# A change to a kernel

A Trainium2 kernel in Tile for eight cores. Each change is traced through the code before it is run; then its result is given, and at the end why.

## The inputs

From the reference program:

~~~python
kernel_name = 'mk_prb_d1_jaxref_r2_f980ef'
~~~

The reference program's inputs, by name, type and shape, before any split over the cores:

~~~text
L0_attn_x: bfloat16 [4, 2048, 512]
L0_attn_W_in: bfloat16 [2048, 512]
L0_attn_conv_w: bfloat16 [1024, 1, 4]
L0_attn_conv_b: bfloat16 [1024]
L0_attn_W_B: bfloat16 [64, 1024]
L0_attn_W_C: bfloat16 [1024, 64]
L0_attn_D_param: bfloat16 [1024]
L0_attn_W_out: bfloat16 [512, 1024]
L0_attn_ln_gamma: bfloat16 [512]
L0_attn_ln_beta: bfloat16 [512]
L0_ffn_gate_w: bfloat16 [8, 512]
L0_ffn_ln_gamma: bfloat16 [512]
L0_ffn_ln_beta: bfloat16 [512]
L0_ffn_fc1s: bfloat16 [8, 2048, 512]
L0_ffn_b1s: bfloat16 [8, 2048]
L0_ffn_fc2s: bfloat16 [8, 512, 2048]
L0_ffn_b2s: bfloat16 [8, 512]
~~~

## The kernel

This version passes the check below.

~~~python
import numpy as np
import ml_dtypes
import concourse.bass as bass
import concourse.tile as tile
from concourse.libnrt import PhysicalAddress, get_dma_mask_from_physical, logical_to_physical_core_id
from concourse import mybir
F32 = mybir.dt.float32
BF16 = mybir.dt.bfloat16
I32 = mybir.dt.int32
U32 = mybir.dt.uint32
ALU = mybir.AluOpType
ACTF = mybir.ActivationFunctionType
AXES = ("core_a", "core_b", "hbm")
GROUP = [list(range(8))]
def input_shard_spec():
    return {
        "L0_ffn_fc1s": (AXES, None, None),
        "L0_ffn_b1s": (AXES, None),
        "L0_ffn_fc2s": (AXES, None, None),
        "L0_ffn_b2s": (AXES, None),
    }
def kernel(tc, ins, outs):
    nc = tc.nc
    x = ins["L0_attn_x"]
    xf = x[:, :, :].flatten_outer_dims()
    out = outs[0][:, :, :].flatten_outer_dims()
    W_in, W_out = ins["L0_attn_W_in"], ins["L0_attn_W_out"]
    W_B, W_C = ins["L0_attn_W_B"], ins["L0_attn_W_C"]
    pid = nc.partition_id()
    P = 128
    pp = np.arange(P)
    tab = {}
    cols = []
    def add(name, a):
        tab[name] = (sum(c.shape[1] for c in cols), a.shape[1])
        cols.append(a.astype(np.float32))
    add("ones", np.ones((P, P)))
    add("tri", (pp[:, None] < pp[None, :]) * 1.0)
    add("ident", np.eye(P))
    add("G", ((pp[:, None] // 8) == np.arange(16)[None, :]) * 1.0)
    NPASS = 7
    add("kstep", np.stack([(pp // 8 + 1) * 16.0 ** -(i + 1) for i in range(NPASS)], 1))
    add("p64", pp[:, None] * 64)
    add("ip1", pp[:, None] + 1 + 128 * np.arange(8)[None, :])
    add("ccol", np.tile(np.arange(64)[None, :], (P, 1)))
    add("mhalf", np.full((P, 8), -0.5))
    cst_np = np.concatenate(cols, 1)
    cst_d = nc.inline_tensor(cst_np, name="cst_tab")
    iota_d = nc.inline_tensor(np.arange(1024, dtype=np.float32)[None, :], name="iota_tab")
    idb_d = nc.inline_tensor(np.eye(P).astype(ml_dtypes.bfloat16), name="idb_tab")
    dec_d = nc.inline_tensor(
        np.tile((0.95 ** np.arange(1, 1025, dtype=np.float64))[None, :], (64, 1)).astype(np.float32), name="dec_tab")
    odd_d = nc.inline_tensor(
        np.tile((np.arange(8) % 2)[:, None], (1, P)).astype(np.float32), name="odd_tab")
    v_all = nc.dram_tensor("v_all", [8192], F32)
    h_all = nc.dram_tensor("h_all", [8, 64], F32)
    CW = (128,) * 4
    CO = (0, 128, 256, 384)
    dense = [nc.dram_tensor(f"dense{i}", [8192, w], BF16) for i, w in enumerate(CW)]
    from contextlib import ExitStack
    with ExitStack() as ctx:
        cp = ctx.enter_context(tc.sbuf_pool(name="const", bufs=1))
        wp = ctx.enter_context(tc.sbuf_pool(name="work", bufs=2))
        ps_t = ctx.enter_context(tc.psum_pool(name="ps_t", bufs=2))
        ps_m = ctx.enter_context(tc.psum_pool(name="ps_m", bufs=4))
        ps_s = ctx.enter_context(tc.psum_pool(name="ps_s", bufs=2))
        warm = cp.tile([1, 2], F32, name="warm")
        nc.vector.memset(warm[:], 0.0)
        nc.scalar.activation(out=warm[:], in_=warm[:], func=ACTF.Silu)
        xo = cp.tile([P, 8, 512], BF16, name="xo")
        xsrc = xf[bass.ds(pid * 1024, 1024), :].rearrange("(p j) d -> p j d", p=P)
        idb = cp.tile([P, P], BF16, name="idb")
        nc.sync.dma_start(out=idb[:], in_=idb_d[:, :])
        wwk = cp.tile([P, 2048], BF16, name="wwk", tag="m4")
        win = wwk[:, 0:1024].rearrange("p (t d) -> p t d", t=2)
        nc.sync.dma_start(out=win, in_=W_in[bass.ds(pid * 256, 256), :].rearrange("(t p) d -> p t d", p=P))
        gw = cp.tile([8, 512], BF16, name="gw")
        nc.sync.dma_start(out=gw[:], in_=ins["L0_ffn_gate_w"][:, :])
        for h in range(2):
            nc.sync.dma_start(out=xo[:, h * 4:h * 4 + 4, :], in_=xsrc[:, h * 4:h * 4 + 4, :])
        cst = cp.tile([P, cst_np.shape[1]], F32, name="cst")
        nc.sync.dma_start(out=cst[:], in_=cst_d[:, :])
        def C(name):
            a, n = tab[name]
            return cst[:, a:a + n]
        halo = cp.tile([3, 512], BF16, name="halo")
        nc.sync.dma_start(out=halo[:], in_=xf[bass.ds((pid // 2) * 2048 + 1021, 3), :])
        odd = cp.tile([P, 1], F32, name="odd")
        nc.sync.dma_start(out=odd[:], in_=odd_d[bass.ds(pid, 1), :].rearrange("a p -> p a"))
        wO = cp.tile([P, 4, P], BF16, name="wO")
        nc.sync.dma_start(out=wO[:], in_=W_out[:, bass.ds(pid * 128, 128)].rearrange("(t p) c -> p t c", p=P))
        prm = cp.tile([40, P], BF16, name="prm")
        nc.sync.dma_start(out=prm[0:8, :], in_=ins["L0_attn_conv_b"][:].rearrange("(a p) -> a p", p=P))
        nc.sync.dma_start(out=prm[8:16, :], in_=ins["L0_attn_D_param"][:].rearrange("(a p) -> a p", p=P))
        nc.sync.dma_start(out=prm[16:32, :], in_=ins["L0_ffn_b1s"][:, :].rearrange("o (a p) -> (o a) p", p=P))
        nc.sync.dma_start(out=prm[32:36, :], in_=ins["L0_ffn_ln_gamma"][:].rearrange("(a p) -> a p", p=P))
        nc.sync.dma_start(out=prm[36:40, :], in_=ins["L0_ffn_ln_beta"][:].rearrange("(a p) -> a p", p=P))
        cwr = cp.tile([8, P, 4], BF16, name="cwr")
        nc.sync.dma_start(out=cwr[:], in_=ins["L0_attn_conv_w"][:, :, :].rearrange("(a p) o k -> a p (o k)", p=P))
        b2r = cp.tile([P, 512], BF16, name="b2r")
        nc.gpsimd.memset(b2r[:], 0.0)
        nc.sync.dma_start(out=b2r[0:1, :], in_=ins["L0_ffn_b2s"][:, :])
        bcw = cp.tile([P, 4096], BF16, name="bcw", tag="cl3")
        wB = bcw[0:64, 0:1024]
        nc.sync.dma_start(out=wB, in_=W_B[:, :])
        wC = bcw[:, 1024:1536].rearrange("p (t s) -> p t s", s=64)
        nc.sync.dma_start(out=wC, in_=W_C[:, :].rearrange("(t p) s -> p t s", p=P))
        lgb = cp.tile([P, 2, 512], BF16, name="lgb")
        nc.sync.dma_start(out=lgb[:, 0, :], in_=ins["L0_attn_ln_gamma"][:].partition_broadcast(P))
        nc.sync.dma_start(out=lgb[:, 1, :], in_=ins["L0_attn_ln_beta"][:].partition_broadcast(P))
        zero = cp.tile([P, 512], BF16, name="zero")
        nc.gpsimd.memset(zero[:], 0.0)
        onesb = cp.tile([P, P], BF16, name="onesb")
        nc.gpsimd.memset(onesb[:], 0.0)
        nc.gpsimd.memset(onesb[0:1, :], 1.0)
        nc.gpsimd.memset(bcw[64:128, 2048:4096], 0.0)
        eps = cp.tile([P, 1], F32, name="eps")
        nc.gpsimd.memset(eps[:], 1e-5)
        c95 = cp.tile([64, 1], F32, name="c95")
        nc.gpsimd.memset(c95[:], 0.95)
        iota = cp.tile([P, 1024], F32, name="iota")
        nc.sync.dma_start(out=iota[:], in_=iota_d[0, :].partition_broadcast(P))
        winb = wwk[:, 1024:2048].rearrange("p (k e) -> p k e", k=4)
        pt = ps_t.tile([P, 4, 2, P], BF16, tag="pt", name="pt")
        for dt in range(4):
            for t in range(2):
                nc.tensor.transpose(pt[:, dt, t, :], win[:, t, dt * 128:(dt + 1) * 128], idb[:])
        nc.scalar.copy(out=winb, in_=pt[:].rearrange("p k t q -> p k (t q)"))
        wot = cp.tile([P, 512], BF16, name="wot")
        pt = ps_t.tile([P, 4, P], BF16, tag="pt", name="pt")
        for t in range(4):
            nc.tensor.transpose(pt[:, t, :], wO[:, t, :], idb[:])
        nc.scalar.copy(out=wot[:], in_=pt[:].rearrange("p t q -> p (t q)"))
        winT = cp.tile([P, 8, 4, 256], BF16, name="winT", tag="big0")
        with tc.collective(replica_groups=GROUP, shared_outs=[winT[:]], sems=1, stream="w") as cc:
            (recv,) = cc.sems
            inc = cc.remote_dma_broadcast_einops(winT[:], winb, remote_sem=recv, repeat="R p k e -> S p R k e")
            wsend = cc.last_trigger
            cc.wait_inc(recv, inc, acquire=[winT[:]])
        def rstd_of(var_ap, shape, tag):
            r = wp.tile(shape, F32, tag=tag, name=tag)
            nc.vector.tensor_scalar(out=r[:], in0=var_ap, scalar1=1e-5, scalar2=None, op0=ALU.add)
            nc.gpsimd.tensor_tensor(out=r[:], in0=r[:], in1=cst[0:shape[0], tab["mhalf"][0]:tab["mhalf"][0] + shape[1]], op=ALU.pow)
            return r
        with tc.high_priority():
            st = cp.tile([P, 8, 6], F32, name="st")
            mv = cp.tile([P, 8, 2], F32, name="mv")
            for j in range(8):
                nc.vector.bn_stats(out=st[:, j, :], in_=xo[:, j, :])
            for j in range(8):
                nc.vector.bn_aggr(out=mv[:, j, :], in_=st[:, j, :])
            with tc.issue_after(wsend.ins):
                rstd = rstd_of(mv[:, :, 1], [P, 8], "rstd")
            sth = cp.tile([3, 6], F32, name="sth")
            mvh = cp.tile([3, 2], F32, name="mvh")
            nc.vector.bn_stats(out=sth[:], in_=halo[:])
            nc.vector.bn_aggr(out=mvh[:], in_=sth[:])
            with tc.issue_after(wsend.ins):
                rh = rstd_of(mvh[:, 1:2], [3, 1], "rh")
            gT = cp.tile([P, 4, 9], BF16, name="gT")
            nc.vector.memset(gT[:, :, 8:9], 1.0)
            pt = ps_t.tile([P, 4, 8], BF16, tag="pt", name="pt")
            for dt in range(4):
                nc.tensor.transpose(pt[:, dt, :], gw[:, dt * 128:(dt + 1) * 128], idb[0:8, 0:8])
            nc.scalar.copy(out=gT[:, :, 0:8], in_=pt[:])
            gsum = cp.tile([P, 8], F32, name="gsum")
            pg = ps_s.tile([P, 8], F32, tag="ps", name="pg")
            onesbb = cp.tile([P, P], BF16, name="onesbb")
            nc.vector.memset(onesbb[:], 1.0)
            for dt in range(4):
                nc.tensor.matmul(pg[:], lhsT=onesbb[:], rhs=gT[:, dt, 0:8], start=dt == 0, stop=dt == 3)
            nc.scalar.copy(out=gsum[:], in_=pg[:])
            xT = cp.tile([P, 4, 1024], BF16, name="xT", tag="x0")
            for dt in range(4):
                pt = ps_t.tile([P, 8, P], BF16, tag="pt", name="pt")
                for j in range(8):
                    nc.tensor.transpose(pt[:, j, :], xo[:, j, dt * 128:(dt + 1) * 128], idb[:])
                eng = nc.scalar.copy
                eng(out=xT[:, dt, :], in_=pt[:].rearrange("p j q -> p (j q)"))
            psc = ps_s.tile([P, 8, 8], F32, tag="ps", name="psc")
            for j in range(8):
                for dt in range(4):
                    nc.tensor.matmul(psc[:, j, :], lhsT=xT[:, dt, j * 128:(j + 1) * 128], rhs=gT[:, dt, 0:8],
                                     start=dt == 0, stop=dt == 3)
            sc = cp.tile([P, 8, 8], F32, name="sc")
            tmp = cp.tile([P, 8, 8], F32, name="tmp")
            nc.vector.tensor_tensor(out=tmp[:], in0=mv[:, :, 0:1].to_broadcast([P, 8, 8]),
                                    in1=gsum[:].unsqueeze(1).to_broadcast([P, 8, 8]), op=ALU.mult)
            nc.vector.tensor_tensor(out=sc[:], in0=psc[:], in1=tmp[:], op=ALU.subtract)
            nc.vector.tensor_tensor(out=sc[:], in0=sc[:], in1=rstd[:].unsqueeze(2).to_broadcast([P, 8, 8]), op=ALU.mult)
            nc.scalar.activation(out=sc[:], in_=sc[:], func=ACTF.Tanh)
            nc.vector.tensor_scalar(out=sc[:], in0=sc[:], scalar1=1.0, scalar2=0.5, op0=ALU.add, op1=ALU.mult)
            vT = cp.tile([8, 1024], F32, name="vT", tag="t4a")
            for h in range(2):
                pv = ps_s.tile([8, 4, P], F32, tag="ps", name="pv")
                for j in range(4):
                    lpv = nc.tensor.transpose(pv[:, j, :], sc[:, h * 4 + j, :], C("ident"))
                nc.vector.tensor_copy(out=vT[:].rearrange("e (q j) -> e j q", j=8)[:, h * 4:(h + 1) * 4, :], in_=pv[:])
            with tc.collective(replica_groups=GROUP, shared_outs=[v_all[:]], sems=1, stream="v") as cc:
                (recv,) = cc.sems
                inc = cc.remote_dma_broadcast_einops(v_all[:], vT[:], remote_sem=recv, rearrange="R S t -> S (R t)")
                vsend = cc.last_trigger
                cc.wait_inc(recv, inc, acquire=[v_all[:]])
        T = cp.tile([P, 129], F32, name="T")
        vA = T[:, 64:128]
        vB = cp.tile([P, 1024], F32, name="vB", tag="t4b")
        with tc.high_priority():
            nc.vector.tensor_copy(out=T[:, 128:129], in_=C("p64"))
            vld = nc.sync.dma_start(out=vB[:], in_=v_all[:].rearrange("(q t) -> q t", q=8).unsqueeze(0).to_broadcast([16, 8, 1024]))
            vld = nc.sync.dma_start(out=vA, in_=v_all[:].rearrange("(p c) -> p c", p=P))
        f2 = cp.tile([P, 4, 2048], BF16, name="f2", tag="nat0")
        def clear(i):
            dmas = []
            w = CW[i]
            for q in range(4):
                dmas.append(nc.sync.dma_start(
                    out=dense[i][q * 2048:(q + 1) * 2048, :].rearrange("(p r) c -> p (r c)", p=P).rearrange("p (a b) -> p a b", b=512),
                    in_=zero[:].unsqueeze(1).to_broadcast([P, w // 32, 512])))
            return dmas
        f1 = cp.tile([P, 16, 512], BF16, name="f1", tag="nat1")
        with tc.issue_after(vld.ins):
            nc.sync.dma_start(out=f1[:], in_=ins["L0_ffn_fc1s"][0].rearrange("(t p) d -> p t d", p=P))
            nc.sync.dma_start(out=f2[:], in_=ins["L0_ffn_fc2s"][0].rearrange("(t p) f -> p t f", p=P))
            lz = (clear(0) + clear(1))[-1]
        xn = cp.tile([P, 8, 512], BF16, name="xn", tag="xn")
        base = xo
        for j in range(8):
            nc.vector.tensor_scalar(out=xn[:, j, :], in0=xo[:, j, :], scalar1=mv[:, j, 0:1], scalar2=rstd[:, j:j + 1],
                                    op0=ALU.subtract, op1=ALU.mult)
        with tc.issue_after(vsend.ins):
            for j in range(8):
                nc.gpsimd.tensor_tensor(out=base[:, j, :], in0=xn[:, j, :], in1=xo[:, j, :], op=ALU.add)
                nc.gpsimd.tensor_tensor(out=base[:, j, :], in0=base[:, j, :], in1=lgb[:, 1, :], op=ALU.add)
        nc.vector.tensor_scalar(out=rh[:], in0=rh[:], scalar1=odd[0:3, :], scalar2=None, op0=ALU.mult)
        xh = cp.tile([3, 512], BF16, name="xh")
        nc.vector.tensor_scalar(out=xh[:], in0=halo[:], scalar1=mvh[:, 0:1], scalar2=rh[:], op0=ALU.subtract, op1=ALU.mult)
        xnT = cp.tile([P, 4, 1024], BF16, name="xnT", tag="x1")
        xhT = cp.tile([P, 4, 3], BF16, name="xhT")
        with tc.issue_after(lpv.ins):
            for dt in range(4):
                pt = ps_t.tile([P, 8, P], BF16, tag="pt", name="pt")
                for j in range(8):
                    nc.tensor.transpose(pt[:, j, :], xn[:, j, dt * 128:(dt + 1) * 128], idb[:])
                (nc.vector.tensor_copy if dt % 2 else nc.scalar.copy)(out=xnT[:, dt, :].rearrange("p (q j) -> p j q", j=8), in_=pt[:])
            pt = ps_t.tile([P, 4, 4], BF16, tag="pt", name="pt")
            for dt in range(4):
                nc.tensor.transpose(pt[:, dt, 0:3], xh[:, dt * 128:(dt + 1) * 128], idb[0:3, 0:3])
            nc.scalar.copy(out=xhT[:], in_=pt[:, :, 0:3])
        pp_ = cp.tile([P, 40], F32, name="pp")
        pt = ps_t.tile([P, 40], BF16, tag="pt", name="pt")
        nc.tensor.transpose(pt[:], prm[:], idb[0:40, 0:40])
        nc.scalar.copy(out=pp_[:], in_=pt[:])
        cb, Dp, b1, ga, be = pp_[:, 0:8], pp_[:, 8:16], pp_[:, 16:32], pp_[:, 32:36], pp_[:, 36:40]
        cw = cp.tile([P, 4, 8], F32, name="cw")
        pt = ps_t.tile([P, 4, 8], BF16, tag="pt", name="pt")
        for k in range(4):
            nc.tensor.transpose(pt[:, k, :], cwr[:, :, k], idb[0:8, 0:8])
        nc.scalar.copy(out=cw[:], in_=pt[:])
        def transpose_rows(dst, src, t0, n_inner, nt, engs):
            for k in range(n_inner):
                pt = ps_t.tile([P, nt, P], BF16, tag="pt", name="pt")
                for t in range(nt):
                    nc.tensor.transpose(pt[:, t, :], src[:, t0 + t, k * 128:(k + 1) * 128], idb[:])
                eng = engs[k % len(engs)]
                eng(out=dst[:, k, t0 * 128:(t0 + nt) * 128], in_=pt[:].rearrange("p t q -> p (t q)"))
        ACP, VCP = nc.scalar.copy, nc.vector.tensor_copy
        def win_t(row, dt):
            return winT[:, row // 256, dt, row % 256:row % 256 + 128]
        sg = cp.tile([P, 8, 1024], BF16, name="sg", tag="sg")
        xi = cp.tile([P, 8, 1028], BF16, name="xi", tag="xi")
        def project(row, c):
            pm = ps_m.tile([P, 512], F32, tag="pm", name="pm")
            for dt in range(4):
                pmm[0] = nc.tensor.matmul(pm[:], lhsT=win_t(row, dt), rhs=xnT[:, dt, c * 512:(c + 1) * 512], start=dt == 0, stop=dt == 3)
            return pm
        def unit(n):
            et, c = n % 16 // 2, n % 2
            pm = project((0 if n < 16 else 1024) + et * 128, c)
            if n < 16:
                nc.scalar.copy(out=xi[:, et, 4 + c * 512:4 + (c + 1) * 512], in_=pm[:])
            else:
                nc.scalar.activation(out=sg[:, et, c * 512:(c + 1) * 512], in_=pm[:], func=ACTF.Silu)
        last = [lpv]
        todo = iter(range(32))
        def units(k):
            with tc.issue_after(last[0].ins):
                for n in [n for _, n in zip(range(k), todo)]:
                    unit(n)
            last[0] = pmm[0]
        pmm = [None]
        ph = ps_s.tile([P, 8, 4], F32, tag="ps", name="ph")
        for et in range(8):
            for dt in range(4):
                nc.tensor.matmul(ph[:, et, 0:3], lhsT=win_t(et * 128, dt), rhs=xhT[:, dt, :], start=dt == 0, stop=dt == 3)
        nc.scalar.copy(out=xi[:, :, 1:4], in_=ph[:, :, 0:3])
        units(4)
        with tc.high_priority():
            lo = cp.tile([P, 1], F32, name="lo")
            nc.vector.memset(lo[:], 0.0)
            for i in range(NPASS):
                thr = wp.tile([P, 1], F32, name="thr")
                nc.vector.tensor_tensor(out=thr[:], in0=lo[:], in1=C("kstep")[:, i:i + 1], op=ALU.add)
                junk = wp.tile([P, 1024], BF16, name="junk", tag="t2", bufs=4)
                cnt = wp.tile([P, 1], F32, name="cnt")
                nc.vector.tensor_scalar(out=junk[:], in0=vB[:], scalar1=thr[:], scalar2=None, op0=ALU.is_ge, op1=ALU.add,
                                        accum_out=cnt[:])
                gc = wp.tile([P, 16], F32, name="gc")
                nc.vector.tensor_scalar(out=gc[:], in0=C("G"), scalar1=cnt[:], scalar2=None, op0=ALU.mult)
                pc = ps_s.tile([P, 16], F32, tag="ps", name="pc")
                with tc.issue_after(last[0].ins):
                    last[0] = nc.tensor.matmul(pc[:], lhsT=C("ones"), rhs=gc[:], start=True, stop=True)
                units(2)
                jk = wp.tile([P, 16], F32, name="jk")
                jj = wp.tile([P, 1], F32, name="jj")
                nc.vector.tensor_scalar(out=jk[:], in0=pc[:], scalar1=1023.5, scalar2=None, op0=ALU.is_ge, op1=ALU.add,
                                        accum_out=jj[:])
                nc.vector.scalar_tensor_tensor(out=lo[:], in0=jj[:], scalar=float(16.0 ** -(i + 1)), in1=lo[:],
                                               op0=ALU.mult, op1=ALU.add)
            gt = cp.tile([P, 64], F32, name="gt")
            eq = cp.tile([P, 64], F32, name="eq")
            c2 = cp.tile([P, 2], F32, name="c2")
            nc.vector.tensor_scalar(out=gt[:], in0=vA, scalar1=lo[:], scalar2=None, op0=ALU.is_gt, op1=ALU.add,
                                    accum_out=c2[:, 0:1])
            nc.vector.tensor_scalar(out=eq[:], in0=vA, scalar1=lo[:], scalar2=None, op0=ALU.is_equal, op1=ALU.add,
                                    accum_out=c2[:, 1:2])
            po = ps_s.tile([P, 1], F32, tag="ps", name="po")
            with tc.issue_after(last[0].ins):
                nc.tensor.matmul(po[:], lhsT=C("ones"), rhs=c2[:, 0:1], start=True, stop=False)
                last[0] = nc.tensor.matmul(po[:], lhsT=C("tri"), rhs=c2[:, 1:2], start=False, stop=True)
            units(1)
            one64 = C("ones")[:, 0:64]
            eqs = cp.tile([P, 64], F32, name="eqs")
            nc.vector.tensor_tensor_scan(out=eqs[:], data0=one64, data1=eq[:], initial=0.0, op0=ALU.mult, op1=ALU.add)
            room = cp.tile([P, 1], F32, name="room")
            nc.vector.tensor_scalar(out=room[:], in0=po[:], scalar1=-1.0, scalar2=1024.5, op0=ALU.mult, op1=ALU.add)
            nc.vector.scalar_tensor_tensor(out=eq[:], in0=eqs[:], scalar=room[:], in1=eq[:], op0=ALU.is_le, op1=ALU.mult)
            sel = gt
            nc.vector.tensor_tensor(out=sel[:], in0=gt[:], in1=eq[:], op=ALU.add)
            rank = eqs
            nc.vector.tensor_tensor_scan(out=rank[:], data0=one64, data1=sel[:], initial=0.0, op0=ALU.mult, op1=ALU.add)
            po = ps_s.tile([P, 1], F32, tag="ps", name="po")
            with tc.issue_after(last[0].ins):
                last[0] = nc.tensor.matmul(po[:], lhsT=C("tri"), rhs=rank[:, 63:64], start=True, stop=True)
            units(2)
            off = cp.tile([P, 2], F32, name="off")
            nc.vector.tensor_copy(out=off[:, 0:1], in_=po[:])
            nc.vector.tensor_tensor(out=off[:, 1:2], in0=off[:, 0:1], in1=rank[:, 63:64], op=ALU.add)
            nc.vector.scalar_tensor_tensor(out=T[:, 0:64], in0=rank[:], scalar=off[:, 0:1], in1=sel[:], op0=ALU.add, op1=ALU.mult)
            M = cp.tile([P, 1024], F32, name="M", tag="m4")
            for h in range(2):
                s = slice(h * 512, h * 512 + 512)
                nc.vector.tensor_scalar(out=M[:, s], in0=iota[:, s], scalar1=off[:, 0:1], scalar2=None, op0=ALU.is_ge)
                nc.vector.scalar_tensor_tensor(out=M[:, s], in0=iota[:, s], scalar=off[:, 1:2], in1=M[:, s], op0=ALU.is_lt, op1=ALU.mult)
            idx = cp.tile([P, 8], I32, name="idx")
            kw = cp.tile([P, 8], F32, name="kw")
            cc_ = cp.tile([P, 8], F32, name="cc_")
            jk2 = cp.tile([P, 64], F32, name="jk2")
            xg = cp.tile([P, 8, 512], BF16, name="xg", tag="x0")
            idxu = idx[:].bitcast(U32)
            Rv = cp.tile([P, 8, 128], F32, name="Rv", tag="t4a")
            for a0 in (0, 2, 4, 6):
                pm = ps_s.tile([P, 2, 129], F32, tag="ps", name="pmx")
                with tc.issue_after(last[0].ins):
                  for a in (0, 1):
                    last[0] = nc.tensor.matmul(pm[:, a, :], lhsT=M[:, (a0 + a) * 128:(a0 + a + 1) * 128], rhs=T[:], start=True, stop=True)
                for a in (0, 1):
                    nc.vector.scalar_tensor_tensor(out=jk2[:], in0=pm[:, a, 0:64], scalar=C("ip1")[:, a0 + a:a0 + a + 1], in1=C("ccol"),
                                                   op0=ALU.is_equal, op1=ALU.mult, accum_out=cc_[:, a0 + a:a0 + a + 1])
                lidx = nc.vector.tensor_tensor(out=idx[:, a0:a0 + 2], in0=cc_[:, a0:a0 + 2], in1=pm[:, :, 128], op=ALU.add)
                for a in (a0, a0 + 1):
                    gat = nc.gpsimd.indirect_dma_start(out=xg[:, a, :], out_offset=None, in_=xf,
                                                       in_offset=bass.IndirectOffsetOnAxis(ap=idxu[:, a:a + 1], axis=0),
                                                       oob_is_err=False)
                nc.scalar.copy(out=Rv[:, a0:a0 + 2, :], in_=pm[:, :, 0:128])
        f1T = cp.tile([P, 4, 2048], BF16, name="f1T", tag="big1")
        for g in range(8):
            units(2)
            with tc.issue_after(last[0].ins):
                pt = ps_t.tile([P, 8, P], BF16, tag="pt", name="pt")
                for t in range(8):
                    last[0] = nc.tensor.transpose(pt[:, t, :], f1[:, g // 4 * 8 + t, g % 4 * 128:(g % 4 + 1) * 128], idb[:])
                nc.scalar.copy(out=f1T[:, g % 4, g // 4 * 1024:(g // 4 + 1) * 1024], in_=pt[:].rearrange("p t q -> p (t q)"))
        with tc.issue_after(lz.ins):
            for d in clear(2) + clear(3):
                tc.add_manual_dep(d.ins, gat.ins.name, mybir.DependencyInfo(mybir.DependencyClass.Sync, mybir.DependencyReason.DATA),
                                  reason="the gathers first")
        u = xi[:, :, 4:1028]
        with tc.issue_after(lidx.ins):
            for et in range(8):
                for c in (1, 0):
                    acc = wp.tile([P, 512], F32, name="acc", tag="t2", bufs=4)
                    o = 1 + c * 512
                    nc.vector.tensor_scalar(out=acc[:], in0=xi[:, et, o:o + 512], scalar1=cw[:, 0, et:et + 1], scalar2=cb[:, et:et + 1],
                                            op0=ALU.mult, op1=ALU.add)
                    for k in range(1, 4):
                        nc.vector.scalar_tensor_tensor(out=acc[:], in0=xi[:, et, o + k:o + k + 512], scalar=cw[:, k, et:et + 1],
                                                       in1=acc[:], op0=ALU.mult, op1=ALU.add)
                    th = wp.tile([P, 512], BF16, name="th")
                    nc.scalar.activation(out=th[:], in_=acc[:], func=ACTF.Tanh, scale=0.5)
                    nc.vector.tensor_scalar(out=th[:], in0=th[:], scalar1=1.0, scalar2=None, op0=ALU.add)
                    lcv = nc.gpsimd.tensor_tensor(out=u[:, et, c * 512:(c + 1) * 512], in0=th[:], in1=acc[:], op=ALU.mult)
        Dh = cp.tile([P, 8], F32, name="Dh")
        nc.vector.tensor_scalar(out=Dh[:], in0=Dp, scalar1=0.5, scalar2=None, op0=ALU.mult)
        yg = xg
        yT = cp.tile([P, 4, 1024], BF16, name="yT", tag="x1")
        sg2 = cp.tile([P, 8, 6], F32, name="sg2")
        mv2 = cp.tile([P, 8, 2], F32, name="mv2")
        r2 = cp.tile([P, 8], F32, name="r2")
        with tc.high_priority():
            for h in range(2):
                hs_ = slice(h * 4, h * 4 + 4)
                with tc.issue_after(lidx.ins):
                    for a in range(h * 4, h * 4 + 4):
                        nc.vector.bn_stats(out=sg2[:, a, :], in_=xg[:, a, :])
                        nc.vector.bn_aggr(out=mv2[:, a, :], in_=sg2[:, a, :])
                nc.vector.tensor_scalar(out=r2[:, hs_], in0=mv2[:, hs_, 1], scalar1=1.0 + 1e-5, scalar2=1e-10, op0=ALU.mult, op1=ALU.add)
                nc.gpsimd.tensor_tensor(out=r2[:, hs_], in0=r2[:, hs_], in1=C("mhalf")[:, hs_], op=ALU.pow)
                for a in range(h * 4, h * 4 + 4):
                    nc.vector.tensor_scalar(out=yg[:, a, :], in0=xg[:, a, :], scalar1=mv2[:, a, 0:1], scalar2=r2[:, a:a + 1],
                                            op0=ALU.subtract, op1=ALU.mult)
        def expert_in(h):
            with tc.high_priority(), tc.issue_after(last[0].ins):
                for dt in range(4):
                    pt = ps_t.tile([P, 4, P], BF16, tag="pt", name="pt")
                    for a in range(4):
                        nc.tensor.transpose(pt[:, a, :], yg[:, h * 4 + a, dt * 128:(dt + 1) * 128], idb[:])
                    o, i_ = yT[:, dt, h * 512:(h + 1) * 512], pt[:].rearrange("p a q -> p (a q)")
                    if dt % 2:
                        nc.vector.tensor_scalar(out=o, in0=i_, scalar1=ga[:, dt:dt + 1], scalar2=be[:, dt:dt + 1], op0=ALU.mult, op1=ALU.add)
                    else:
                        nc.scalar.activation(out=o, in_=i_, func=ACTF.Identity, scale=ga[:, dt:dt + 1], bias=be[:, dt:dt + 1])
        for a in range(8):
            nc.vector.scalar_tensor_tensor(out=jk2[:], in0=Rv[:, a, 0:64], scalar=C("ip1")[:, a:a + 1], in1=Rv[:, a, 64:128],
                                           op0=ALU.is_equal, op1=ALU.mult, accum_out=kw[:, a:a + 1])
        f2T = cp.tile([P, 16, 512], BF16, name="f2T", tag="f2T")
        hTs = [cp.tile([P, 8, 1024], BF16, name="hTa", tag="big0")]
        def expert1(ft, c):
            pm = ps_m.tile([P, 512], F32, tag="pm", name="pm")
            for dt in range(4):
                mm = nc.tensor.matmul(pm[:], lhsT=f1T[:, dt, ft * 128:(ft + 1) * 128], rhs=yT[:, dt, c * 512:(c + 1) * 512],
                                      start=dt == 0, stop=dt == 3)
            nc.scalar.activation(out=hTs[ft // 8][:, ft % 8, c * 512:(c + 1) * 512], in_=pm[:], func=ACTF.Gelu_apprx_tanh,
                                 bias=b1[:, ft:ft + 1])
            return mm
        def fc2_t(g):
            pt = ps_t.tile([P, 2, 512], BF16, tag="pt", name="pt")
            for h in range(2):
                for t in range(4):
                    ft = g * 2 + h
                    nc.tensor.transpose(pt[:, h, t * 128:(t + 1) * 128], f2[:, t, ft * 128:(ft + 1) * 128], idb[:])
            ACP(out=f2T[:, g * 2:g * 2 + 2, :], in_=pt[:])
        expert_in(0)
        for c in range(2):
            for ft in range(8):
                last[0] = expert1(ft, c)
                if ft % 2:
                    fc2_t(c * 4 + ft // 2)
                if (ft, c) == (4, 0):
                    expert_in(1)
        hTs.append(cp.tile([P, 8, 1024], BF16, name="hTb", tag="nat0"))
        for ft in range(8, 16):
            for c in range(2):
                expert1(ft, c)
        with tc.high_priority():
            wBT = bcw[:, 1536:2048].rearrange("p (t s) -> p t s", s=64)
            pt = ps_t.tile([P, 8, 64], BF16, tag="pt", name="pt")
            for t in range(8):
                nc.tensor.transpose(pt[:, t, :], wB[:, t * 128:(t + 1) * 128], idb[0:64, 0:64])
            VCP(out=wBT, in_=pt[:])
            wCT = bcw[0:64, 2048:3072]
            pt = ps_t.tile([64, 8, P], BF16, tag="pt", name="pt")
            for t in range(8):
                nc.tensor.transpose(pt[:, t, :], wC[:, t, :], idb[:])
            VCP(out=wCT, in_=pt[:].rearrange("s t q -> s (t q)"))
            bu = cp.tile([64, 1024], F32, name="bu", tag="t4a")
            for c in range(2):
                pm = ps_m.tile([64, 512], F32, tag="pm", name="pm")
                for et in range(8):
                    nc.tensor.matmul(pm[:], lhsT=wBT[:, et, :], rhs=u[:, et, c * 512:(c + 1) * 512], start=et == 0, stop=et == 7)
                nc.vector.tensor_scalar(out=bu[:, c * 512:(c + 1) * 512], in0=pm[:], scalar1=0.025, scalar2=None, op0=ALU.mult)
            hs = bu
            nc.vector.tensor_tensor_scan(out=hs[:], data0=c95[:].to_broadcast([64, 1024]), data1=bu[:], initial=0.0,
                                         op0=ALU.mult, op1=ALU.add)
            phe = ps_s.tile([1, 64], F32, tag="ps", name="phe")
            nc.tensor.matmul(phe[:], lhsT=hs[:, 1023:1024], rhs=cst[0:64, tab["ident"][0]:tab["ident"][0] + 64], start=True, stop=True)
            hrow = cp.tile([1, 64], F32, name="hrow")
            nc.vector.tensor_copy(out=hrow[:], in_=phe[:])
            with tc.collective(replica_groups=GROUP, shared_outs=[h_all[:, :]], sems=1, stream="h") as cc:
                (recv,) = cc.sems
                inc = cc.remote_dma_broadcast_einops(h_all[:, :], hrow[:], remote_sem=recv, repeat="R o s -> S (R o) s")
                hsend = cc.last_trigger
                cc.wait_inc(recv, inc, acquire=[h_all[:, :]])
            dec = cp.tile([64, 1024], F32, name="dec", tag="t4b")
            nc.sync.dma_start(out=dec[:], in_=dec_d[:, :])
            car = cp.tile([64, 1], F32, name="car")
            nc.sync.dma_start(out=car[:], in_=h_all[bass.ds((pid // 2) * 2, 1), :].rearrange("a s -> s a"))
            nc.vector.tensor_scalar(out=car[:], in0=car[:], scalar1=odd[0:64, :], scalar2=None, op0=ALU.mult)
            hsb = bcw[0:64, 3072:4096]
            nc.vector.scalar_tensor_tensor(out=hsb, in0=dec[:], scalar=car[:], in1=hs[:], op0=ALU.mult, op1=ALU.add)
        woT = cp.tile([P, 8, 512], BF16, name="woT", tag="x1")
        with tc.issue_after(hsend.ins):
            with tc.collective(replica_groups=GROUP, shared_outs=[woT[:]], sems=1, stream="wo") as cc:
                (recv,) = cc.sems
                inc = cc.remote_dma_broadcast_einops(woT[:], wot[:], remote_sem=recv, repeat="R p d -> S p R d")
                cc.wait_inc(recv, inc, acquire=[woT[:]])
        arv = {}
        ocp = []
        scat = {}
        def expert2(h, a):
            w, o = CW[h], CO[h]
            pm = ps_m.tile([P, w], F32, tag="pm", name="pm")
            for ft in range(16):
                nc.tensor.matmul(pm[:], lhsT=hTs[ft // 8][:, ft % 8, a * 128:(a + 1) * 128], rhs=f2T[:, ft, o:o + w],
                                 start=ft == 0, stop=False)
            nc.tensor.matmul(pm[:], lhsT=onesb[:], rhs=b2r[:, o:o + w], start=False, stop=True)
            oo = wp.tile([P, 128], BF16, name="oo", bufs=8)
            ocp.append(nc.scalar.activation(out=oo[:, 0:w], in_=pm[:], func=ACTF.Copy, scale=kw[:, a:a + 1]))
            sct = nc.gpsimd.indirect_dma_start(out=dense[h][:, :], out_offset=bass.IndirectOffsetOnAxis(ap=idxu[:, a:a + 1], axis=0),
                                               in_=oo[:, 0:w], in_offset=None, oob_is_err=False)
            for one in scat.setdefault(h, []):
                tc.declare_no_dep(sct.ins, one.ins, reason="a list names a token once, so its rows do not overlap")
            scat[h].append(sct)
        def exchange(h):
            w = CW[h]
            for g, tag in enumerate((("big1",), ("nat1",), ("sg",), ("big1",))[h]):
                n = 8
                t = cp.tile([P, 8, n, w], BF16, name=f"arv{h}{g}", tag=tag)
                arv[h, g] = t
                with tc.collective(replica_groups=GROUP, shared_outs=[t[:]], sems=1, stream=f"a{h}{g}") as cc:
                    (recv,) = cc.sems
                    inc = cc.remote_dma_broadcast_einops(
                        t[:], dense[h][:, :].rearrange("(s p j) c -> s p j c", p=P, j=8)[:, :, g * n:(g + 1) * n, :],
                        remote_sem=recv, rearrange="R S p j c -> S p R j c")
                    cc.wait_inc(recv, inc, acquire=[t[:]])
        yy = u
        ylast = []
        def state_out(et):
            for c in range(2):
                pm = ps_m.tile([P, 512], F32, tag="pm", name="pm")
                nc.tensor.matmul(pm[:], lhsT=bcw[:, 2048 + et * 128:2048 + (et + 1) * 128], rhs=bcw[:, 3072 + c * 512:3072 + (c + 1) * 512], start=True, stop=True)
                s = slice(c * 512, (c + 1) * 512)
                nc.vector.scalar_tensor_tensor(out=yy[:, et, s], in0=u[:, et, s], scalar=Dh[:, et:et + 1], in1=pm[:],
                                               op0=ALU.mult, op1=ALU.add)
                ylast.append(nc.vector.tensor_tensor(out=yy[:, et, s], in0=yy[:, et, s], in1=sg[:, et, s], op=ALU.mult))
        def presum(i, q):
            A = arv[i, 0][:, :, q * 4:q * 4 + 4, :].rearrange("p r j c -> p r (j c)")
            for n in (4, 2, 1):
                nc.vector.tensor_tensor(out=A[:, 0:n], in0=A[:, 0:n], in1=A[:, n:2 * n], op=ALU.add)
            part = base[:, q * 4:q * 4 + 4, i * 128:i * 128 + 128]
            nc.vector.tensor_tensor(out=part, in0=arv[i, 0][:, 0, q * 4:q * 4 + 4, :], in1=part, op=ALU.add)
        ets = iter(range(8))
        with tc.manual_schedule(engines={mybir.EngineType.PE}):
            for h in range(4):
                for a in range(8):
                    expert2(h, a)
                    if (h, a) in ((0, 6), (0, 7), (1, 1), (1, 2), (1, 4), (1, 5), (1, 7), (2, 0)):
                        state_out(next(ets))
                    if h == 3 and a in (0, 1):
                        with tc.issue_after(ylast[-1].ins):
                            presum(0, a)
                exchange(h)
        with tc.issue_after(ylast[-1].ins):
            presum(1, 0)
            presum(1, 1)
        stz = cp.tile([P, 8, 6], F32, name="stz")
        mvz = cp.tile([P, 8, 2], F32, name="mvz")
        rss = {}
        with tc.issue_after(ocp[2].ins):
            nc.scalar.activation(out=warm[:], in_=warm[:], func=ACTF.Sqrt)
        def attend(j):
            if j % 2 == 0:
                rss[j // 2] = wp.tile([P, 2, 256], BF16, name="rs", bufs=4)
            pm = ps_m.tile([P, 512], F32, tag="pm", name="pm")
            for ct in range(8):
                nc.tensor.matmul(pm[:], lhsT=yy[:, ct, :].rearrange("p (q j) -> p j q", j=8)[:, j, :], rhs=woT[:, ct, :],
                                 start=ct == 0, stop=False)
            nc.tensor.matmul(pm[:], lhsT=idb[:], rhs=xn[:, j, :], start=False, stop=True)
            nc.vector.bn_stats(out=stz[:, j, :], in_=pm[:])
            nc.vector.bn_aggr(out=mvz[:, j, :], in_=stz[:, j, :])
            sd = wp.tile([P, 1], F32, name="sd")
            nc.scalar.activation(out=sd[:], in_=mvz[:, j, 1:2], func=ACTF.Sqrt, bias=eps[:])
            rz = wp.tile([P, 1], F32, name="rz")
            nc.vector.reciprocal(out=rz[:], in_=sd[:])
            nb = wp.tile([P, 1], F32, name="nb")
            nc.vector.scalar_tensor_tensor(out=nb[:], in0=mvz[:, j, 0:1], scalar=-1.0, in1=rz[:], op0=ALU.mult, op1=ALU.mult)
            zn = wp.tile([P, 512], BF16, name="zn")
            nc.scalar.activation(out=zn[:], in_=pm[:], func=ACTF.Identity, scale=rz[:], bias=nb[:])
            nc.vector.tensor_tensor(out=zn[:], in0=zn[:], in1=lgb[:, 0, :], op=ALU.mult)
            nc.vector.tensor_tensor(out=rss[j // 2][:, j % 2, :], in0=zn[:, 0:256], in1=base[:, j, 0:256], op=ALU.add)
            nc.vector.tensor_tensor(out=base[:, j, 256:512], in0=zn[:, 256:512], in1=base[:, j, 256:512], op=ALU.add)
        big = {}
        place = {(0, 0): ("nat0", 0), (0, 1): ("nat0", 1), (0, 2): ("f2T", 0), (0, 3): ("f2T", 1),
                 (1, 0): ("big0", 0), (1, 1): ("big0", 1), (1, 2): ("nat1", 0), (1, 3): ("nat1", 1)}
        def col_of(h, k):
            tag, n = place[h, k]
            if tag not in big:
                big[tag] = cp.tile([P, 2, 8, 512], BF16, name=f"col_{tag}", tag=tag)
            return big[tag][:, n]
        def combine(h, k):
            if h == 0:
                rs = rss[k]
            else:
                rs = wp.tile([P, 2, 256], BF16, name="rt", bufs=4)
                pm = ps_m.tile([P, 2, 256], F32, tag="pm", name="pm")
                for i in (2, 3):
                    for r in range(8):
                        nc.tensor.matmul(pm[:, :, (i - 2) * 128:(i - 1) * 128], lhsT=idb[:], rhs=arv[i, 0][:, r, k * 2:k * 2 + 2, :],
                                         start=r == 0, stop=r == 7)
                nc.vector.tensor_tensor(out=rs[:], in0=pm[:], in1=base[:, k * 2:k * 2 + 2, 256:512], op=ALU.add)
            col = col_of(h, k)
            ov = out.rearrange("(r p j) c -> p r j c", p=P, j=8)[:, :, k * 2:k * 2 + 2, h * 256:(h + 1) * 256]
            with tc.collective(replica_groups=GROUP, shared_outs=[col], sems=1, stream=f"c{h}{k}") as cc:
                (recv,) = cc.sems
                for arm in tc.SwitchCoreId([mybir.EngineType.Pool, mybir.EngineType.SP]):
                    lg = arm.logical
                    rank = lg % 8
                    pas = [logical_to_physical_core_id(lg - rank + i, arm.node_id_4 & 1, trn_type="TRN2") for i in range(8)]
                    me, to = pas[rank], pas[0]
                    dst = PhysicalAddress.from_phys(to)
                    if rank:
                        cc.remote_dma(col[:, rank, :], rs[:].rearrange("p j c -> p (j c)"), remote_sem=recv, pid=dst.pnc, routing_id=arm.pa.rid,
                                      dma_engine_mask=get_dma_mask_from_physical(me, to))
                    else:
                        cc.wait_entry_barrier(synchronizes=[col])
                        n = sum(bin(get_dma_mask_from_physical(i, to)).count("1") for i in pas[1:])
                        cc.wait_inc(recv, n, acquire=[col])
                        nc.sync.dma_start(out=ov[:, 0], in_=rs[:])
                        for jj in range(2):
                            nc.sync.dma_start(out=ov[:, 1:8, jj], in_=col[:, 1:8, jj * 256:(jj + 1) * 256])
        for step in ("a0", "a1", "c00", "a2", "a3", "c01", "a4", "c10", "c11", "a5", "c02", "c12", "a6", "a7", "c03", "c13"):
            if step[0] == "a":
                attend(int(step[1]))
            else:
                combine(int(step[1]), int(step[2]))
~~~

## The check

Each version is built for the chip and then run in the instruction-level simulator with its race detector on. The run must end, and the outputs must be finite and agree with the reference within bounds. A version can fail by a data race, a semaphore race, a deadlock, NaN or inf, wrong values, a read of memory that it has not written, or a refusal by the build. The simulator fills memory that was never written with NaN and refuses most reads of bytes that still belong to an earlier tile. Tile gives a tile its slot at its first write; tiles of one tag take their slots in the order in which the code first writes them, while other ready work may be reordered; a deadlock over slots is found when the kernel is built.

## Change 1, to the kernel above

~~~diff
--- before.py
+++ after.py
@@ -180,7 +180,7 @@
             psc = ps_s.tile([P, 8, 8], F32, tag="ps", name="psc")
             for j in range(8):
                 for dt in range(4):
-                    nc.tensor.matmul(psc[:, j, :], lhsT=xT[:, dt, j * 128:(j + 1) * 128], rhs=gT[:, dt, 0:8],
+                    lsc = nc.tensor.matmul(psc[:, j, :], lhsT=xT[:, dt, j * 128:(j + 1) * 128], rhs=gT[:, dt, 0:8],
                                      start=dt == 0, stop=dt == 3)
             sc = cp.tile([P, 8, 8], F32, name="sc")
             tmp = cp.tile([P, 8, 8], F32, name="tmp")
@@ -236,7 +236,7 @@
         nc.vector.tensor_scalar(out=xh[:], in0=halo[:], scalar1=mvh[:, 0:1], scalar2=rh[:], op0=ALU.subtract, op1=ALU.mult)
         xnT = cp.tile([P, 4, 1024], BF16, name="xnT", tag="x1")
         xhT = cp.tile([P, 4, 3], BF16, name="xhT")
-        with tc.issue_after(lpv.ins):
+        with tc.issue_after(lsc.ins):
             for dt in range(4):
                 pt = ps_t.tile([P, 8, P], BF16, tag="pt", name="pt")
                 for j in range(8):
@@ -287,6 +287,13 @@
                 for n in [n for _, n in zip(range(k), todo)]:
                     unit(n)
             last[0] = pmm[0]
+        f1T = cp.tile([P, 4, 2048], BF16, name="f1T", tag="big1")
+        def fc1_t(g):
+            with tc.issue_after(last[0].ins):
+                pt = ps_t.tile([P, 8, P], BF16, tag="pt", name="pt")
+                for t in range(8):
+                    last[0] = nc.tensor.transpose(pt[:, t, :], f1[:, g // 4 * 8 + t, g % 4 * 128:(g % 4 + 1) * 128], idb[:])
+                nc.scalar.copy(out=f1T[:, g % 4, g // 4 * 1024:(g // 4 + 1) * 1024], in_=pt[:].rearrange("p t q -> p (t q)"))
         pmm = [None]
         ph = ps_s.tile([P, 8, 4], F32, tag="ps", name="ph")
         for et in range(8):
@@ -310,6 +317,8 @@
                 with tc.issue_after(last[0].ins):
                     last[0] = nc.tensor.matmul(pc[:], lhsT=C("ones"), rhs=gc[:], start=True, stop=True)
                 units(2)
+                if i:
+                    fc1_t(i - 1)
                 jk = wp.tile([P, 16], F32, name="jk")
                 jj = wp.tile([P, 1], F32, name="jj")
                 nc.vector.tensor_scalar(out=jk[:], in0=pc[:], scalar1=1023.5, scalar2=None, op0=ALU.is_ge, op1=ALU.add,
@@ -372,37 +381,32 @@
                                                        in_offset=bass.IndirectOffsetOnAxis(ap=idxu[:, a:a + 1], axis=0),
                                                        oob_is_err=False)
                 nc.scalar.copy(out=Rv[:, a0:a0 + 2, :], in_=pm[:, :, 0:128])
-        f1T = cp.tile([P, 4, 2048], BF16, name="f1T", tag="big1")
-        for g in range(8):
-            units(2)
-            with tc.issue_after(last[0].ins):
-                pt = ps_t.tile([P, 8, P], BF16, tag="pt", name="pt")
-                for t in range(8):
-                    last[0] = nc.tensor.transpose(pt[:, t, :], f1[:, g // 4 * 8 + t, g % 4 * 128:(g % 4 + 1) * 128], idb[:])
-                nc.scalar.copy(out=f1T[:, g % 4, g // 4 * 1024:(g // 4 + 1) * 1024], in_=pt[:].rearrange("p t q -> p (t q)"))
+        for g in (6, 7):
+            units(3)
+            fc1_t(g)
+        units(1)
         with tc.issue_after(lz.ins):
             for d in clear(2) + clear(3):
                 tc.add_manual_dep(d.ins, gat.ins.name, mybir.DependencyInfo(mybir.DependencyClass.Sync, mybir.DependencyReason.DATA),
                                   reason="the gathers first")
         u = xi[:, :, 4:1028]
-        with tc.issue_after(lidx.ins):
-            for et in range(8):
-                for c in (1, 0):
-                    acc = wp.tile([P, 512], F32, name="acc", tag="t2", bufs=4)
-                    o = 1 + c * 512
-                    nc.vector.tensor_scalar(out=acc[:], in0=xi[:, et, o:o + 512], scalar1=cw[:, 0, et:et + 1], scalar2=cb[:, et:et + 1],
-                                            op0=ALU.mult, op1=ALU.add)
-                    for k in range(1, 4):
-                        nc.vector.scalar_tensor_tensor(out=acc[:], in0=xi[:, et, o + k:o + k + 512], scalar=cw[:, k, et:et + 1],
-                                                       in1=acc[:], op0=ALU.mult, op1=ALU.add)
-                    th = wp.tile([P, 512], BF16, name="th")
-                    nc.scalar.activation(out=th[:], in_=acc[:], func=ACTF.Tanh, scale=0.5)
-                    nc.vector.tensor_scalar(out=th[:], in0=th[:], scalar1=1.0, scalar2=None, op0=ALU.add)
-                    lcv = nc.gpsimd.tensor_tensor(out=u[:, et, c * 512:(c + 1) * 512], in0=th[:], in1=acc[:], op=ALU.mult)
+        for et in range(8):
+            for c in (1, 0):
+                acc = wp.tile([P, 512], F32, name="acc", tag="t2", bufs=4)
+                o = 1 + c * 512
+                nc.vector.tensor_scalar(out=acc[:], in0=xi[:, et, o:o + 512], scalar1=cw[:, 0, et:et + 1], scalar2=cb[:, et:et + 1],
+                                        op0=ALU.mult, op1=ALU.add)
+                for k in range(1, 4):
+                    nc.vector.scalar_tensor_tensor(out=acc[:], in0=xi[:, et, o + k:o + k + 512], scalar=cw[:, k, et:et + 1],
+                                                   in1=acc[:], op0=ALU.mult, op1=ALU.add)
+                th = wp.tile([P, 512], BF16, name="th")
+                nc.scalar.activation(out=th[:], in_=acc[:], func=ACTF.Tanh, scale=0.5)
+                nc.vector.tensor_scalar(out=th[:], in0=th[:], scalar1=1.0, scalar2=None, op0=ALU.add)
+                lcv = nc.gpsimd.tensor_tensor(out=u[:, et, c * 512:(c + 1) * 512], in0=th[:], in1=acc[:], op=ALU.mult)
         Dh = cp.tile([P, 8], F32, name="Dh")
         nc.vector.tensor_scalar(out=Dh[:], in0=Dp, scalar1=0.5, scalar2=None, op0=ALU.mult)
         yg = xg
-        yT = cp.tile([P, 4, 1024], BF16, name="yT", tag="x1")
+        yT = [cp.tile([P, 4, 512], BF16, name="yTa", tag="m4")]
         sg2 = cp.tile([P, 8, 6], F32, name="sg2")
         mv2 = cp.tile([P, 8, 2], F32, name="mv2")
         r2 = cp.tile([P, 8], F32, name="r2")
@@ -418,17 +422,16 @@
                 for a in range(h * 4, h * 4 + 4):
                     nc.vector.tensor_scalar(out=yg[:, a, :], in0=xg[:, a, :], scalar1=mv2[:, a, 0:1], scalar2=r2[:, a:a + 1],
                                             op0=ALU.subtract, op1=ALU.mult)
-        def expert_in(h):
+        def expert_in(h, dt):
             with tc.high_priority(), tc.issue_after(last[0].ins):
-                for dt in range(4):
-                    pt = ps_t.tile([P, 4, P], BF16, tag="pt", name="pt")
-                    for a in range(4):
-                        nc.tensor.transpose(pt[:, a, :], yg[:, h * 4 + a, dt * 128:(dt + 1) * 128], idb[:])
-                    o, i_ = yT[:, dt, h * 512:(h + 1) * 512], pt[:].rearrange("p a q -> p (a q)")
-                    if dt % 2:
-                        nc.vector.tensor_scalar(out=o, in0=i_, scalar1=ga[:, dt:dt + 1], scalar2=be[:, dt:dt + 1], op0=ALU.mult, op1=ALU.add)
-                    else:
-                        nc.scalar.activation(out=o, in_=i_, func=ACTF.Identity, scale=ga[:, dt:dt + 1], bias=be[:, dt:dt + 1])
+                pt = ps_t.tile([P, 4, P], BF16, tag="pt", name="pt")
+                for a in range(4):
+                    last[0] = nc.tensor.transpose(pt[:, a, :], yg[:, h * 4 + a, dt * 128:(dt + 1) * 128], idb[:])
+                o, i_ = yT[h][:, dt, :], pt[:].rearrange("p a q -> p (a q)")
+                if dt % 2:
+                    nc.vector.tensor_scalar(out=o, in0=i_, scalar1=ga[:, dt:dt + 1], scalar2=be[:, dt:dt + 1], op0=ALU.mult, op1=ALU.add)
+                else:
+                    nc.scalar.activation(out=o, in_=i_, func=ACTF.Identity, scale=ga[:, dt:dt + 1], bias=be[:, dt:dt + 1])
         for a in range(8):
             nc.vector.scalar_tensor_tensor(out=jk2[:], in0=Rv[:, a, 0:64], scalar=C("ip1")[:, a:a + 1], in1=Rv[:, a, 64:128],
                                            op0=ALU.is_equal, op1=ALU.mult, accum_out=kw[:, a:a + 1])
@@ -437,7 +440,7 @@
         def expert1(ft, c):
             pm = ps_m.tile([P, 512], F32, tag="pm", name="pm")
             for dt in range(4):
-                mm = nc.tensor.matmul(pm[:], lhsT=f1T[:, dt, ft * 128:(ft + 1) * 128], rhs=yT[:, dt, c * 512:(c + 1) * 512],
+                mm = nc.tensor.matmul(pm[:], lhsT=f1T[:, dt, ft * 128:(ft + 1) * 128], rhs=yT[c][:, dt, :],
                                       start=dt == 0, stop=dt == 3)
             nc.scalar.activation(out=hTs[ft // 8][:, ft % 8, c * 512:(c + 1) * 512], in_=pm[:], func=ACTF.Gelu_apprx_tanh,
                                  bias=b1[:, ft:ft + 1])
@@ -449,14 +452,18 @@
                     ft = g * 2 + h
                     nc.tensor.transpose(pt[:, h, t * 128:(t + 1) * 128], f2[:, t, ft * 128:(ft + 1) * 128], idb[:])
             ACP(out=f2T[:, g * 2:g * 2 + 2, :], in_=pt[:])
-        expert_in(0)
+        for dt in range(4):
+            expert_in(0, dt)
+            units(1)
+        yT.append(cp.tile([P, 4, 512], BF16, name="yTb", tag="x1"))
         for c in range(2):
             for ft in range(8):
-                last[0] = expert1(ft, c)
+                with tc.issue_after(last[0].ins):
+                    last[0] = expert1(ft, c)
                 if ft % 2:
                     fc2_t(c * 4 + ft // 2)
-                if (ft, c) == (4, 0):
-                    expert_in(1)
+                if c == 0 and ft >= 4:
+                    expert_in(1, ft - 4)
         hTs.append(cp.tile([P, 8, 1024], BF16, name="hTb", tag="nat0"))
         for ft in range(8, 16):
             for c in range(2):
~~~

### Trace

1. The hunks, in order.
 - psc loop: binds `lsc` to each psc matmul; the last one survives.
 - xnT block: `issue_after(lpv.ins)` becomes `issue_after(lsc.ins)`; touches PE order, the ps_t tag "pt" and tag "x1".
 - New `f1T` (tag "big1") and `fc1_t(g)`, placed ahead of the threshold loop; touches f1 and "pt".
 - Threshold loop: `fc1_t(i - 1)` for i of 1 to 6.
 - The old eight-trip f1 loop becomes g in (6, 7) with `units(3)`, then `units(1)`.
 - Convolution: loses `issue_after(lidx.ins)`; touches "t2", th, xi.
 - `yT` becomes a list: yTa in "m4", yTb in "x1", each [128, 4, 512] BF16.
 - `expert_in(h, dt)` handles one dt and sets `last[0]`; `expert1` reads `yT[c]`.
 - Call order: four `expert_in(0, dt)` with `units(1)`, then yTb, then expert1 under `issue_after`, with `expert_in(1, ft - 4)` at c = 0, ft of 4 to 7.

2. Names. `lsc` is bound in the high-priority block before its use. `fc1_t` uses `f1`, created before xn, and `last`, created with `last = [lpv]`, where lpv is still bound. `pmm = [None]` now comes after the definition of `fc1_t` but before any call to `units`. Each assignment to `last[0]` sets a list element, so no closure needs `nonlocal`.

3. Are all 32 units still made? `units(4)` gives 0–3. Seven trips of `units(2)` give 4–17; the trip i = 5 ends with unit 15. `units(1)` makes 18 and `units(2)` makes 19 and 20, so 21 are done. Then 3 + 3 + 1 reaches 28, and the four `units(1)` between expert_in calls make 28–31. In `zip(range(k), todo)` the range ends first, so no number of `todo` is lost. The total is 32. Every xi unit (n < 16) precedes the convolution in code, and sg units 16–31 precede `state_out`.

4. Is f1T complete? Calls are g = 0 to 5 from i = 1 to 6, then 6 and 7. For g = 0 it writes `f1T[:, 0, 0:1024]` from f1 rows 0–7; for g = 5 it writes `f1T[:, 1, 1024:2048]` from rows 8–15; g = 7 writes `f1T[:, 3, 1024:2048]`. All eight quarters exist before expert1. f1 is written by `nc.sync.dma_start(out=f1[:], ...)`, ordered after `vld`, and vld waits only on the v collective and v_all. That load does not wait on the threshold chain, so the earlier transposes cannot wait on their own results. The transpose output is BF16 in a BF16 PSUM tile with unit step and even 128-element runs, the form for which the Trainium skill's PSUM page says each element lands at its own address.

5. Can ps_t (two slots) lock up? From the xnT block to the last fc2_t, code order of "pt" is now: four for xnT, one for xhT, prm, cwr, fc1_t 0–7, expert_in(0, 0..3), then expert_in(1, ·) mixed with fc2_t. Each tile is read by its copy in the same call, before the next "pt" is written. A high-priority fc1_t(0) may want a slot while the normal-priority prm and cwr transposes are still due. Those depend on input DMAs, idb and their own evacuations, never on fc1_t, so they become ready and free the slots. No release points from a later reader back to an earlier needed write.

6. Does the weaker anchor `lsc` remove a data order? The xnT transposes read xn, which is made from mv, rstd and xo; none of it comes from lpv. They may now run before the pv transposes, which use ps_s rather than ps_t. `base` overwrites xo on GpSimd after vsend; the xT transposes and the xn writes read xo earlier in code and Tile keeps those WAR dependencies. ph comes after psc, pv, pv in ps_s, and pv is read by its own `tensor_copy`. No order that carried data was lost.

7. In the threshold loop, does fc1_t break the PE chain? In trip i = 1, pc's matmul is issued, then units 6 and 7, then the eight transposes, and `last[0]` is the last transpose. Trip 2's pc matmul gets an edge to it. All edges go forward; pc's own reader `jk` needs only pc. The two ps_s slots get no extra tile. This adds delay before a later pc but no cycle.

8. Does the convolution need `lidx`? It reads xi, cw and cb, and writes acc, th and u. For c = 1, o = 513, the taps read xi columns 513–1027 and u writes 516–1027. For c = 0 the taps read 1–515 and u writes 4–515. The c = 0 reads do not meet the c = 1 output, and the c = 0 writes at 513–515 follow the c = 1 reads by tracked WAR. acc shares "t2" with junk: 512 × 4 = 2048 bytes against 1024 × 2 = 2048, four slots. All seven junk tiles come first in code, and each is last accessed by its own instruction. acc is released by the multiply that makes u. Neither waits on lidx. On GpSimd, an lcv multiply may come before a gather, but they touch different bytes.

9. Tag "m4". wwk, M and yTa are 4096 bytes each. M's last readers are the pmx matmuls, which come before any `expert_in(0, ·)` in code, so yTa's first write, by ACT for dt = 0, waits only for earlier work. Expert_in's inputs yg come from gathers that need idx, also earlier. There is no cycle here and no byte growth.

10. Tag "x1" is where yT's move could bite: would yTb overwrite xnT before unit 31 reads it, or block that read? Units 28–31 are emitted between the expert_in(0, ·) calls, and they read xnT. Those four write yTa only, in m4. yTb is first written by `expert_in(1, 0)` after expert1(4, 0), behind unit 31 in code and in the PE chain. Had yT remained one tile in x1, its first write would have waited on later units; the split removes that wait. yTb is 4096 bytes in an 8192-byte slot. woT, the next owner, is created after the last expert1.

11. Does each expert1 find its yT? `expert1(ft, 0)` reads yTa, whose four dt were written by the four calls before. For h = 1, `expert_in(1, 0..3)` run after ft = 4, 5, 6, 7 of c = 0; expert1(0, 1) follows with all four dt present. In the last loop, ft of 8 to 15, both halves exist. Columns match: old `yT[:, dt, c*512:...]` equals new `yT[c][:, dt, :]`. Indices a of `h * 4 + a` still cover 0–3 and 4–7.

12. Other reused tags. hTa takes big0 from winT: winT's last readers, unit 31's matmuls, precede expert1(0, 0). hTb takes nat0 from f2: fc2_t gets c*4 + ft//2 = 0 to 7, all before hTb's first write. big1 passes from f1T to arv00 after the last expert1. pm (four slots) is read by each unit's own copy or activation. None of these has an earlier write waiting on a later reader.

13. Weighing. No name, count, operand or tag check left a fault. The riskiest new access is the write of yTb into xnT's slot with units delayed as late as 31; it is closed by `units(1)` standing ahead of `yT.append(...)` and by yTa's separate m4 slot. The second risk is the high-priority fc1_t queueing behind normal-priority ps_t tiles, which step 5 found acyclic. The forecast is a pass, with remaining doubt mainly about slot scheduling.

Verdict before the run: it passes the check (chance of passing: 89 in 100).

### Result

The version passed the check.

## Why change 1 passed

A near version deadlocked:

~~~text
concourse.bass_interp.DeadlockException: Deadlock detected!
Tile arv00_1704 (needed by I-1706, InstRemoteDMABroadcastHostgenTriggerAnt from kernel.py::535) is waiting for a slot of tag 'big1' of pool 'const' (bufs=1); all of that tag's slots are held by f1T_438.
Tile arv20_2132 (needed by I-2134, InstRemoteDMABroadcastHostgenTriggerAnt from kernel.py::535) is waiting for a slot of tag 'sg' of pool 'const' (bufs=1); all of that tag's slots are held by sg_436.
Tile yT_1052 (needed by I-1099, InstActivation from kernel.py::434) is waiting for a slot of tag 'x1' of pool 'const' (bufs=1); all of that tag's slots are held by xnT_377.
[cut]
~~~

From that version to this one:

~~~diff
--- before.py
+++ after.py
@@ -407,5 +407,5 @@
         nc.vector.tensor_scalar(out=Dh[:], in0=Dp, scalar1=0.5, scalar2=None, op0=ALU.mult)
         yg = xg
-        yT = cp.tile([P, 4, 1024], BF16, name="yT", tag="x1")
+        yT = [cp.tile([P, 4, 512], BF16, name="yTa", tag="m4")]
         sg2 = cp.tile([P, 8, 6], F32, name="sg2")
         mv2 = cp.tile([P, 8, 2], F32, name="mv2")
@@ -428,5 +428,5 @@
                 for a in range(4):
                     last[0] = nc.tensor.transpose(pt[:, a, :], yg[:, h * 4 + a, dt * 128:(dt + 1) * 128], idb[:])
-                o, i_ = yT[:, dt, h * 512:(h + 1) * 512], pt[:].rearrange("p a q -> p (a q)")
+                o, i_ = yT[h][:, dt, :], pt[:].rearrange("p a q -> p (a q)")
                 if dt % 2:
                     nc.vector.tensor_scalar(out=o, in0=i_, scalar1=ga[:, dt:dt + 1], scalar2=be[:, dt:dt + 1], op0=ALU.mult, op1=ALU.add)
@@ -441,5 +441,5 @@
             pm = ps_m.tile([P, 512], F32, tag="pm", name="pm")
             for dt in range(4):
-                mm = nc.tensor.matmul(pm[:], lhsT=f1T[:, dt, ft * 128:(ft + 1) * 128], rhs=yT[:, dt, c * 512:(c + 1) * 512],
+                mm = nc.tensor.matmul(pm[:], lhsT=f1T[:, dt, ft * 128:(ft + 1) * 128], rhs=yT[c][:, dt, :],
                                       start=dt == 0, stop=dt == 3)
             nc.scalar.activation(out=hTs[ft // 8][:, ft % 8, c * 512:(c + 1) * 512], in_=pm[:], func=ACTF.Gelu_apprx_tanh,
@@ -456,4 +456,5 @@
             expert_in(0, dt)
             units(1)
+        yT.append(cp.tile([P, 4, 512], BF16, name="yTb", tag="x1"))
         for c in range(2):
             for ft in range(8):
~~~

The likeliest place to break was the slot of tag "x1". Its bytes pass from xnT to yT, and xnT's readers are the `project` matmuls. Change 1 puts `units(1)` after each `expert_in(0, dt)`, so units 28–31 still read xnT after the first expert input has been written.

The near version kept `yT = cp.tile([P, 4, 1024], BF16, name="yT", tag="x1")`. Its first write, the activation of `expert_in(0, 0)`, needed x1 before units 28–31. Each `expert_in` also sets `last[0]` to its transposes, and `units` runs under `issue_after(last[0].ins)`. So the activation waits for xnT's release, the release waits for those units, and unit 30 onward waits behind the transposes of `expert_in(0, 2)`, which need a "pt" slot while the blocked yT writes of `expert_in(0, 0)` and `expert_in(0, 1)` hold both. The message names this pair: yT_1052, needed by an InstActivation, waits for x1 held by xnT_377. That the ring closes through "pt" is likely; the message is cut. The arv00 and arv20 lines are probably later waits behind it.

Here yTa is in "m4", whose earlier owner M has its last readers, the pmx matmuls, earlier in code. yTb takes "x1" only at `expert_in(1, 0)`, after unit 31. The rule, one slot per bufs=1 tag, comes from the code and the message.

On a chip. No chip run of this version is shown, and a pass in the simulator leaves that open.

The trace in hindsight. The forecast was right. Step 10 decided it: it asked whether yT's write could wait on later units and closed it with the split; step 9 closed the new owner of "m4". Step 3's count holds: the trip i = 5 ends with unit 15, and its total of 32 recounts. The result settles the doubt about slot scheduling that step 13 left.

To carry over. When readers of a bufs=1 tile are moved behind the first write of that tag's next tile, check that nothing the readers need hangs on that write.
